# A change to a kernel

A Trainium2 kernel in raw Bass. Each change is traced through the code before it is run; then its result is given, and at the end why.

## The inputs

The reference program's inputs, by name, type and shape:

~~~text
x: float32 [1024, 512]
src: int32 [16384]
dst: int32 [16384]
L0_gnn_W: float32 [512, 512]
L0_gnn_b: float32 [512]
L0_ffn_router_w: float32 [512, 8]
L0_ffn_router_b: float32 [8]
L0_ffn_w1: float32 [8, 512, 1024]
L0_ffn_b1: float32 [8, 1024]
L0_ffn_wg: float32 [8, 1024, 1024]
L0_ffn_bg: float32 [8, 1024]
L0_ffn_wv: float32 [8, 1024, 1024]
L0_ffn_bv: float32 [8, 1024]
L0_ffn_w2: float32 [8, 1024, 512]
L0_ffn_b2: float32 [8, 512]
L1_gnn_wc: float32 [512, 512]
L1_gnn_wn: float32 [512, 512]
L1_gnn_bias: float32 [512]
L1_ffn_Wr: float32 [512, 8]
L1_ffn_br: float32 [8]
L1_ffn_W1: float32 [8, 512, 256]
L1_ffn_W2: float32 [8, 512, 256]
L1_ffn_W3: float32 [8, 256, 512]
~~~

## The kernel

This version passes the check below. Parts that the changes do not touch are left out, as marked.

~~~python
import concourse.bass as bass
from concourse import mybir
from contextlib import ExitStack
def gnn_moe_two_layer_kernel(
    nc, x, src, dst, gnn0_w, gnn0_b, router0_w, router0_b, w1, b1, wg, bg, wv, bv, w2, b2,
    wc, wn, gnn1_b, router1_w, router1_b, e1_w1, e1_w2, e1_w3, out,
):
    f32, bf16, f16, i32 = mybir.dt.float32, mybir.dt.bfloat16, mybir.dt.float16, mybir.dt.int32
    ALU = mybir.AluOpType
    ACT = mybir.ActivationFunctionType
    AX = mybir.AxisListType.X
    ds = bass.ds
    P = 128
    T, D = x.shape
    NT = T // P
    DK = D // P
    EDGES = src.shape[0]
    CG = 4
    NG = EDGES // (CG * P)
    E, _, H = w1.shape
    HK = H // P
    HALF = 512
    H1 = e1_w1.shape[2]
    HK1 = H1 // P
    SLOTS0 = 2 * T // P + E + 1
    SLOTS1 = T // P + E + 1
    NOH = 2
    EPS = 1e-5
    BIG = 1e30
    SPLIT = 2048.0
    W_UP, H_UP, G_UP = 512.0, 4.0, 1.0 / 16
    PIECE = 1024
    W1P, WGP, WVP, W2P = DK * H // PIECE, HK * H // PIECE, HK * H // PIECE, HK * D // PIECE
    UPP, DOWNP = W1P + WGP, WVP + W2P
    EP = UPP + DOWNP
    RING = 6
    ctx = ExitStack()
    with ctx:
        def sb(name, shape, dt=f32):
            return ctx.enter_context(nc.sbuf_tensor(name, shape, dt))
        def sem(name):
            return ctx.enter_context(nc.semaphore(name))
        def dram(name, shape, dt=f32):
            return nc.dram_tensor(name, shape, dt, kind="Internal").ap()
        counts_d = dram("edge_counts", [2, NT, P, T], f16)
        x_saved = dram("x_saved", [T, D])
        slots0_x = dram("slots0_x", [SLOTS0 * P, D])
        slots0_y = dram("slots0_y", [SLOTS0 * P, D])
        slots1_x = dram("slots1_x", [SLOTS1 * P, D])
        slots1_y = dram("slots1_y", [SLOTS1 * P, D])
        X = sb("X", [P, NT, D])
        SPARE = 3 * PIECE // 2
        U = sb("U", [P, (2 * UPP + DOWNP) * PIECE + SPARE])
        R = sb("R", [P, 9216])
        def region(at, *shape, dt=f32):
            n = 1
            for m in shape:
                n *= m
            words = n if dt in (f32, i32) else n // 2
            v = R[:, at:at + words]
            if dt != f32:
                v = v.bitcast(dt)
            if len(shape) == 2:
                v = v.rearrange("p (a b) -> p a b", a=shape[0])
            if len(shape) == 3:
                v = v.rearrange("p (a b c) -> p a b c", a=shape[0], b=shape[1])
            return v
        UH = U[:, :].bitcast(f16)
        UP0, UP1, DOWN = 0, UPP, 2 * UPP
        def place(block):
            return block * PIECE + (SPARE if block >= UP1 else 0)
        def half(block, low, cols):
            second = (1 - low) if UP1 <= block < DOWN else low
            at = 2 * place(block) + second * PIECE
            return UH[:, at + cols.start:at + cols.stop]
        X_flat = X[:, :, :].rearrange("p i d -> p (i d)")
        ring = [X_flat[:, r * PIECE:(r + 1) * PIECE] for r in range(4)] + [region(4096, PIECE), region(4096 + PIECE, PIECE)]
        W1_AT, WG_AT = (UP0, UP1 + WGP), (UP0 + W1P, UP1)
        def up_group(q, g):
            n = UPP // 3
            return (list(range(UP0 + g * n, UP0 + (g + 1) * n)), list(range(UP1 + UPP - 1 - g * n, UP1 + UPP - 1 - (g + 1) * n, -1)))[q]
        def raw_piece(q, block):
            at = place(block) + (1 - 2 * q) * SPARE
            return U[:, at:at + PIECE]
        def load_up(eng, q, g, e):
            blocks = sorted(up_group(q, g))
            w, first = (w1, blocks[0] - W1_AT[q]) if g == 0 else (wg, blocks[0] - WG_AT[q])
            part = w[ds(e, 1), first * P:(first + len(blocks)) * P, :].rearrange("a (k p) c -> p (a k) c", p=P)
            at = place(blocks[0]) + (1 - 2 * q) * SPARE
            to = U[:, at:at + len(blocks) * PIECE].rearrange("p (k c) -> p k c", c=PIECE)
            eng.dma_start(to, part).then_inc(up_in[g], 16)
        half_flat = U[:, 0:UPP * PIECE].bitcast(f16)
        CAB = half_flat[:, 0:2 * NT * T].rearrange("p (m s) -> p m s", s=T)
        wv_flat = U[:, place(DOWN):place(DOWN + WVP)]
        AT = wv_flat[:, 0:NT * T // 2].bitcast(f16).rearrange("p (t s) -> p t s", t=NT)
        split_flat = wv_flat[:, NT * T // 2:NT * T // 2 + NT * D].bitcast(f16)
        XA = split_flat[:, 0:NT * D].rearrange("p (i d) -> p i d", i=NT)
        XB = split_flat[:, NT * D:2 * NT * D].rearrange("p (i d) -> p i d", i=NT)
        w2_flat = U[:, place(DOWN + WVP):place(DOWN + DOWNP)]
        MT = w2_flat.rearrange("p (k t) -> p k t", k=DK)
        XNT = w2_flat.rearrange("p (i k t) -> p i k t", i=NT, k=DK)
        ct_stage = region(0, 2, T)
        ca_stage = region(2048, 2, T, dt=f16)
# ... lines 104 to 109 stand in the diff
        edges_i = region(0, 2, CG * P, dt=i32)[0:NG]
        edges_f = region(1024, 2, CG * P)[0:NG]
        W_raw = region(4352, DK, D)
        WT = region(6400, DK, D)
        bias_bc = region(8448, D)
        iota_h = region(6400, T, dt=f16)
        XN = region(0, NT, D)
        ident = sb("ident", [P, P])
        ones_b = sb("ones_b", [P, P], bf16)
        upper_b = sb("upper_b", [P, P], bf16)
        ones_f = sb("ones_f", [P, 1])
        eps_t = sb("eps_t", [P, 1])
        tile_lo = sb("tile_lo", [P, NT])
        chunk_up = sb("chunk_up", [P, 1])
        chunk_down = sb("chunk_down", [P, 1])
        e_key = sb("e_key", [P, NT, E])
        e_idx = sb("e_idx", [P, NT, E])
        k128 = sb("k128", [P, E, 8])
        before = sb("before", [P, E, E])
        last_tok = sb("last_tok", [P, NT])
        b1T = sb("b1T", [P, E * HK])
        etab = sb("etab", [1, 2 * NT], i32)
        parts = sb("parts", [1, 1], i32)
        rtab = sb("rtab", [1, 2 * E + 1], i32)
        plan = sb("plan", [1, E], i32)
        rtab1 = sb("rtab1", [1, 2 * E + 1], i32)
        expert_of = sb("expert_of", [1, SLOTS1 + 1], i32)
        slot_idx = sb("slot_idx", [P, SLOTS1 + 1, E])
        slot_row = sb("slot_row", [P, SLOTS1 + 1])
        slot_cmp = region(8192, SLOTS1 + 1, E)
        sm = sb("sm", [P, 8, NT])
        mv = sb("mv", [P, NT, 2])
        bst = sb("bst", [P, NT, 6])
        rstd = sb("rstd", [P, NT])
        dinv = sb("dinv", [P, NT])
        wdeg = sb("wdeg", [P, NT])
        dinv_ab = sb("dinv_ab", [P, NT, 2], f16)
        rw_sb = sb("rw_sb", [P, DK, E])
        rb_bc = sb("rb_bc", [P, E])
        rw1_sb = sb("rw1_sb", [P, DK, E])
        rb1_bc = sb("rb1_bc", [P, E])
        rt = region(8704, 6 * NT, E).rearrange("p (a i) e -> p a i e", a=6)
        cmp8 = sb("cmp8", [P, E, 8])
        oh_b = sb("oh_b", [P, NT, E], bf16)
        oh2_b = sb("oh2_b", [P, NT, E], bf16)
        topv = sb("topv", [P, 2, NT])
        gate = sb("gate", [P, 2, NT])
        nexp = sb("nexp", [P, 3, E])
        dest = sb("dest", [P, 2, NT])
        dest_i = sb("dest_i", [P, 2, NT], i32)
        PS = ctx.enter_context(nc.psum_tensor("PS", [P, 8, HALF], f32))
        dve_own, act_own, pool_own, pe_own = sem("dve_own"), sem("act_own"), sem("pool_own"), sem("pe_own")
        own_count = {}
        def after(eng, own, ins):
            own_count[id(own)] = own_count.get(id(own), 0) + 1
            ins.then_inc(own, 1)
            eng.wait_ge(own, own_count[id(own)])
        edges_in, x_in, gnn0_in, r_in, zeros_out = (
            sem(n) for n in "edges_in x_in gnn0_in r_in zeros_out".split())
        up_in = [sem(f"up_in{g}") for g in range(3)]
        ring_in = [sem(f"ring_in{i}") for i in range(RING)]
        hi_done, lo_done = sem("hi_done"), sem("lo_done")
# ... lines 172 to 177 stand in the diff
        cb_made = sem("cb_made")
        counts_out = [sem(f"counts_out{i}") for i in range(2)]
        edge_rows, edge_T_ps, span, span_ps, etab_ready = (
            sem(n) for n in "edge_rows edge_T_ps span span_ps etab_ready".split())
        wt_ps, wt_sb = sem("wt_ps"), sem("wt_sb")
        with nc.Block() as block:
            @block.sync
            def _(sp):
                sp.dma_start(edges_i[:, 0, :], src.rearrange("(k e) -> k e", e=CG * P)).then_inc(edges_in, 16)
                sp.dma_start(edges_i[:, 1, :], dst.rearrange("(k e) -> k e", e=CG * P)).then_inc(edges_in, 16)
                sp.dma_start(W_raw, gnn0_w.rearrange("(o p) d -> p o d", p=P)).then_inc(gnn0_in, 16)
                sp.dma_start(b1_rows[:, :], b1.rearrange("e (j p) -> (e j) p", p=P)).then_inc(gnn0_in, 16)
                sp.dma_start(X[:, :, :], x.rearrange("(i p) d -> p i d", p=P)).then_inc(x_in, 16)
                sp.dma_start(bias_bc, gnn0_b.rearrange("(a d) -> a d", a=1).broadcast_to([P, D])).then_inc(gnn0_in, 16)
                for r_sb, rb, r_dram, rb_dram in ((rw_sb, rb_bc, router0_w, router0_b),
                                                  (rw1_sb, rb1_bc, router1_w, router1_b)):
                    sp.dma_start(r_sb[:, :, :], r_dram.rearrange("(k p) e -> p k e", p=P)).then_inc(r_in, 16)
                    sp.dma_start(rb[:, :], rb_dram.rearrange("(a e) -> a e", a=1).broadcast_to([P, E])).then_inc(r_in, 16)
                sp.wait_ge(consts_ready, 1)
                zeros = zero_b.bitcast(f32).rearrange("p (a d) -> p a d", a=1)
                for slots, n in ((slots0_x, SLOTS0), (slots1_x, SLOTS1)):
                    sp.dma_start(slots.rearrange("(p s) d -> p (s d)", p=P).rearrange("p (m c) -> p m c", c=D // 2),
                                 zeros.broadcast_to([P, 2 * n, D // 2])).then_inc(zeros_out, 16)
                for t in range(NT):
                    sp.wait_ge(counts_copied, t + 1)
                    sp.dma_start(counts_d[0, t], ca_stage[:, t % 2, :]).then_inc(counts_out[t % 2], 16)
                    sp.wait_ge(cb_made, t + 1)
                    sp.dma_start(counts_d[1, t], cb_stage[:, t % 2, :]).then_inc(counts_out[t % 2], 16)
                    if t == 0:
                        for e in range(2):
                            for g in range(3 - e):
                                load_up(sp, e, g, e)
                for i in range(2):
                    sp.wait_ge(counts_out[i], 32 * (NT // 2))
                sp.wait_ge(zeros_out, 32)
            @block.gpsimd
            def _(pool):
                def own(ins):
                    after(pool, pool_own, ins)
                own(nc.gpsimd.memset(ident[:, :], 0.0))
                own(nc.gpsimd.affine_select(out=ident[:, :], in_=ident[:, :], compare_op=ALU.not_equal, fill=1.0,
                                            base=0, pattern=[[-1, P]], channel_multiplier=1))
                own(nc.gpsimd.iota(tile_lo[:, :], [[P, NT]], base=0, channel_multiplier=0,
                                   allow_small_or_imprecise_dtypes=True))
                own(nc.gpsimd.iota(chunk_up[:, :], [[0, 1]], base=1, channel_multiplier=1,
                                   allow_small_or_imprecise_dtypes=True))
                own(nc.gpsimd.iota(chunk_down[:, :], [[0, 1]], base=NG, channel_multiplier=-1,
                                   allow_small_or_imprecise_dtypes=True))
                own(nc.gpsimd.memset(zero_b, 0.0))
                nc.gpsimd.iota(iota_h[:, :], [[1, T]], base=0, channel_multiplier=0,
                               allow_small_or_imprecise_dtypes=True).then_inc(consts_ready, 1)
                own(nc.gpsimd.memset(ones_b[:, :], 1.0))
                own(nc.gpsimd.memset(ones_f[:, :], 1.0))
                own(nc.gpsimd.memset(eps_t[:, :], EPS))
                own(nc.gpsimd.affine_select(out=upper_b[:, :], in_=ones_b[:, :], compare_op=ALU.is_gt, fill=0.0,
                                            base=0, pattern=[[1, P]], channel_multiplier=-1))
                own(nc.gpsimd.iota(e_key[:, :, :], [[0, NT], [-1, E]], base=E, channel_multiplier=0,
                                   allow_small_or_imprecise_dtypes=True))
                own(nc.gpsimd.iota(e_idx[:, :, :], [[0, NT], [1, E]], base=0, channel_multiplier=0,
                                   allow_small_or_imprecise_dtypes=True))
                own(nc.gpsimd.iota(k128[:, :, :], [[0, E], [P, 8]], base=P, channel_multiplier=0,
                                   allow_small_or_imprecise_dtypes=True))
                own(nc.gpsimd.memset(before[:, :, :], 1.0))
                own(nc.gpsimd.affine_select(out=before[:, :, :], in_=before[:, :, :], compare_op=ALU.is_gt, fill=0.0,
                                            base=0, pattern=[[1, E], [-1, E]], channel_multiplier=0))
                own(nc.gpsimd.iota(slot_idx[:, :, :], [[1, SLOTS1 + 1], [0, E]], base=0, channel_multiplier=0,
                                   allow_small_or_imprecise_dtypes=True))
                own(nc.gpsimd.memset(last_tok[:, :], 0.0))
                own(nc.gpsimd.affine_select(out=last_tok[:, :], in_=last_tok[:, :], compare_op=ALU.not_equal, fill=1.0,
                                            base=-(T - 1), pattern=[[P, NT]], channel_multiplier=1))
                for t in range(NT):
                    pool.wait_ge(counts_copied, t + 1)
                    if t >= 2:
                        pool.wait_ge(counts_out[t % 2], 32 * (t // 2))
                    nc.gpsimd.tensor_tensor(cb_stage[:, t % 2, :], ct_stage[:, t % 2, :], ca_stage[:, t % 2, :],
                                            ALU.subtract).then_inc(cb_made, 1)
                    own(nc.gpsimd.tensor_scalar(AT[:, t, :], ct_stage[:, t % 2, :], 1.0, None, ALU.min))
                    nc.gpsimd.affine_select(out=AT[:, t, t * P:(t + 1) * P], in_=AT[:, t, t * P:(t + 1) * P],
                                            compare_op=ALU.not_equal, fill=1.0, base=0, pattern=[[-1, P]],
                                            channel_multiplier=1).then_inc(at_ready, 1)
            @block.vector
            def _(dve):
                def own(ins):
                    after(dve, dve_own, ins)
                dve.wait_ge(edges_in, 32)
                nc.vector.tensor_copy(edges_f[:, :, :], edges_i[:, :, :]).then_inc(edge_rows, 1)
                dve.wait_ge(edge_rows, 1)
                dve.wait_ge(consts_ready, 1)
                g = slice(0, NG)
                own(nc.vector.tensor_reduce(sm[g, 0, 0:1], edges_f[:, 1, :], AX, ALU.min))
                own(nc.vector.tensor_reduce(sm[g, 0, 1:2], edges_f[:, 1, :], AX, ALU.max))
                own(nc.vector.tensor_scalar(sm[g, 1, :], tile_lo[g, :], sm[g, 0, 1:2], None, ALU.is_le))
                own(nc.vector.tensor_scalar(sm[g, 2, :], tile_lo[g, :], float(P), sm[g, 0, 0:1], ALU.add, ALU.is_gt))
                own(nc.vector.tensor_tensor(sm[g, 1, :], sm[g, 1, :], sm[g, 2, :], ALU.mult))
                nc.vector.tensor_scalar(sm[g, 3, :], sm[g, 1, :], chunk_down[g, 0:1], None, ALU.mult)
                nc.vector.tensor_scalar(sm[g, 4, :], sm[g, 1, :], chunk_up[g, 0:1], None, ALU.mult).then_inc(span, 1)
                dve.wait_ge(edge_T_ps, 1)
                own(nc.vector.tensor_copy(edges_T[:, :, :, :],
                                          PS[:, 0, 0:2 * CG * NG].rearrange("p (a b k) -> p a b k", a=2, b=CG)))
                dve.wait_ge(span_ps, 1)
                own(nc.vector.tensor_reduce(sm[0:NT, 5, 0:1], PS[0:NT, 1, 0:NG], AX, ALU.max))
                own(nc.vector.tensor_reduce(sm[0:NT, 6, 0:1], PS[0:NT, 1, NG:2 * NG], AX, ALU.max))
                own(nc.vector.tensor_scalar(sm[0:NT, 5, 0:1], sm[0:NT, 5, 0:1], -1.0, float(NG), ALU.mult, ALU.add))
# ... lines 281 to 286 stand in the diff
                for t in range(NT):
                    first = dve.value_load(etab[0:1, t:t + 1], min_val=0, max_val=NG - 1)
                    n = dve.value_load(etab[0:1, NT + t:NT + t + 1], min_val=1, max_val=NG)
                    with dve.Fori(0, n) as j:
                        k = nc.s_assert_within(first + j, 0, NG - 1,
                                               skip_runtime_bounds_check_because="a span ends at the last group")
# ... lines 293 to 304 stand in the diff
                pe.wait_ge(consts_ready, 1)
                pe.wait_ge(edge_rows, 1)
                for m in range(2 * CG):
                    last = nc.tensor.transpose(PS[:, 0, m * NG:(m + 1) * NG], edges_f[:, m // CG, m % CG * P:(m % CG + 1) * P],
                                               ident[0:NG, 0:NG])
                last.then_inc(edge_T_ps, 1)
                pe.wait_ge(span, 1)
                nc.tensor.transpose(PS[0:NT, 1, 0:NG], sm[0:NG, 3, :], ident[0:NG, 0:NG])
                nc.tensor.transpose(PS[0:NT, 1, NG:2 * NG], sm[0:NG, 4, :], ident[0:NG, 0:NG]).then_inc(span_ps, 1)
                pe.wait_ge(span, 2)
                nc.tensor.matmul(PS[0:1, 1, 256:256 + NT], sm[0:NT, 5, 0:1], ident[0:NT, 0:NT], start=True, stop=True)
# ... lines 316 to 321 stand in the diff
                        pe.wait_ge(counts_copied, t - 1)
                    acc = [PS[:, 2 + 2 * (t % 2) + b, :] for b in range(2)]
                    for b in range(2):
                        last = nc.tensor.matmul(acc[b], zero_b[:, 0:P], zero_b[:, :], start=True, stop=False,
# ... lines 326 to 344 stand in the diff
                        act.wait_ge(at_ready, t - 1)
                    counts = PS[:, 2 + 2 * (t % 2):4 + 2 * (t % 2), :].rearrange("p a b -> p (a b)")
                    nc.scalar.activation(ct_stage[:, t % 2, :], counts, ACT.Copy)
                    nc.scalar.activation(ca_stage[:, t % 2, :], counts, ACT.Copy).then_inc(counts_copied, 1)
        def norm_stats(own, act_ready, act_done, gathered=False):
            for i in range(0 if gathered else NT):
                nc.vector.bn_stats(bst[:, i, :], X[:, i, :])
            own(nc.vector.tensor_copy(sm[:, 7, 0:1], ones_f[:, :]))
            for i in range(NT):
                last = nc.vector.bn_aggr(mv[:, i, :], bst[:, i, :])
            last.then_inc(act_ready, 1)
        stats0, std0 = sem("stats0"), sem("std0")
        deg_ps, deg_sb, dinv_ready = sem("deg_ps"), sem("deg_sb"), sem("dinv_ready")
        xn_ready, xa_ready = sem("xn_ready"), sem("xa_ready")
        wdeg_ps, xs_ready, mt_ps, mt_sb, out_ps, out_done = (
            sem(n) for n in "wdeg_ps xs_ready mt_ps mt_sb out_ps out_done".split())
        with nc.Block() as block:
            @block.tensor
            def _(pe):
                for i in range(NT):
                    for c in range(NT):
                        last = nc.tensor.matmul(PS[:, 0, i:i + 1], AT[:, c, i * P:(i + 1) * P], ones_b[:, 0:1],
                                                start=(c == 0), stop=(c == NT - 1))
                last.then_inc(deg_ps, 1)
                pe.wait_ge(gnn0_in, 48)
                for dk in range(DK):
                    for o in range(DK):
                        last = nc.tensor.transpose(PS[:, 4 + dk, o * P:(o + 1) * P],
                                                   W_raw[:, o, dk * P:(dk + 1) * P], ident[:, :])
                    last.then_inc(wt_ps, 1)
                pe.wait_ge(gnn0_in, 48)
                nc.tensor.transpose(PS[:, 2, 0:E * HK], b1_rows[:, :], ident[0:E * HK, 0:E * HK]).then_inc(wt_ps, 1)
                pe.wait_ge(dinv_ready, 1)
                for i in range(NT):
                    for c in range(NT):
                        last = nc.tensor.matmul(PS[:, 1, 2 * i:2 * i + 2], AT[:, c, i * P:(i + 1) * P], dinv_ab[:, c, :],
                                                start=(c == 0), stop=(c == NT - 1))
                last.then_inc(wdeg_ps, 1)
                pe.wait_ge(xs_ready, NT)
                for g in range(2 * DK):
                    dk, rh = g // 2, g % 2
                    if g >= 2:
                        pe.wait_ge(mt_sb, g - 1)
                    else:
                        pe.wait_ge(wt_sb, DK + 1)
                    for m, part in enumerate((XA, XB)):
                        for c in range(NT):
                            last = nc.tensor.matmul(PS[:, 2 + g % 2, :], part[:, c, dk * P:(dk + 1) * P],
                                                    AT[:, c, rh * HALF:(rh + 1) * HALF], start=(m == 0 and c == 0),
                                                    stop=(m == 1 and c == NT - 1))
                    last.then_inc(mt_ps, 1)
                pe.wait_ge(mt_sb, 2 * DK)
                for i in range(NT):
                    if i >= 2:
                        pe.wait_ge(out_done, i - 1)
                    for dk in range(DK):
                        last = nc.tensor.matmul(PS[:, 4 + i % 2, :], MT[:, dk, i * P:(i + 1) * P], WT[:, dk, :],
                                                start=(dk == 0), stop=(dk == DK - 1))
                    last.then_inc(out_ps, 1)
            @block.vector
            def _(dve):
                def own(ins):
                    after(dve, dve_own, ins)
                dve.wait_ge(x_in, 16)
                norm_stats(own, stats0, std0)
                dve.wait_ge(deg_ps, 1)
                nc.vector.tensor_copy(sm[:, 0, :], PS[:, 0, 0:NT]).then_inc(deg_sb, 1)
                dve.wait_ge(std0, 2)
                nc.vector.reciprocal(rstd[:, :], sm[:, 1, :])
                own(nc.vector.reciprocal(dinv[:, :], sm[:, 2, :]))
                own(nc.vector.scalar_tensor_tensor(rstd[:, :], rstd[:, :], SPLIT, dinv[:, :], ALU.mult, ALU.mult))
                own(nc.vector.tensor_scalar(dinv_ab[:, :, 0], dinv[:, :], SPLIT, None, ALU.mult))
                nc.vector.scalar_tensor_tensor(dinv_ab[:, :, 1], dinv[:, :], SPLIT, dinv_ab[:, :, 0], ALU.mult,
                                               ALU.subtract).then_inc(dinv_ready, 1)
                for i in range(NT + 1):
                    if i < NT:
                        nc.vector.tensor_scalar(XN[:, i, :], X[:, i, :], mv[:, i, 0:1], rstd[:, i:i + 1],
                                                ALU.subtract, ALU.mult).then_inc(xn_ready, 1)
                    if i >= 1:
                        dve.wait_ge(xa_ready, i)
# ... lines 425 to 437 left out
            def _(act):
                act.wait_ge(stats0, 1)
                nc.scalar.activation(sm[:, 1, :], mv[:, :, 1], ACT.Sqrt, bias=eps_t[:, 0:1]).then_inc(std0, 1)
# ... lines 441 to 446 left out
                nc.scalar.activation(b1T[:, :], PS[:, 2, 0:E * HK], ACT.Copy, scale=H_UP).then_inc(wt_sb, 1)
# ... lines 448 to 450 left out
                for g in range(2 * DK):
                    dk, rh = g // 2, g % 2
                    act.wait_ge(mt_ps, g + 1)
                    nc.scalar.activation(MT[:, dk, rh * HALF:(rh + 1) * HALF], PS[:, 2 + g % 2, :], ACT.Copy,
                                         scale=1.0 / SPLIT).then_inc(mt_sb, 1)
# ... lines 456 to 459 left out
        class Norm:
            def __init__(self, n):
                self.stats, self.std, self.normed = sem(f"stats_{n}"), sem(f"std_{n}"), sem(f"normed_{n}")
                self.xnt_ps, self.xnt_sb = sem(f"xnt_ps_{n}"), sem(f"xnt_sb_{n}")
        class Routing(Norm):
            def __init__(self, n):
                super().__init__(n)
                self.logits_ps, self.exp_in, self.exp_out = sem(f"logits_ps_{n}"), sem(f"exp_in_{n}"), sem(f"exp_out_{n}")
                self.mask_ready, self.pos_ps, self.dest_ready = sem(f"mask_ready_{n}"), sem(f"pos_ps_{n}"), sem(f"dest_ready_{n}")
                self.pairs_ready, self.pairs_ps, self.scattered = sem(f"pairs_ready_{n}"), sem(f"pairs_ps_{n}"), sem(f"scattered_{n}")
# ... lines 470 to 478 left out
        def norm_std(act, r):
            act.wait_ge(r.stats, 1)
            nc.scalar.activation(sm[:, 1, :], mv[:, :, 1], ACT.Sqrt, bias=eps_t[:, 0:1]).then_inc(r.std, 1)
# ... lines 482 to 503 left out
        def top_two(own):
            for k in range(2):
                vals = rt[:, 0] if k == 0 else rt[:, 3]
                own(nc.vector.tensor_reduce(topv[:, k, :], vals, AX, ALU.max))
                own(nc.vector.tensor_tensor(rt[:, 4], vals, spread(topv[:, k, :], P, NT, E), ALU.is_equal))
                own(nc.vector.tensor_tensor(rt[:, 4], rt[:, 4], e_key[:, :, :], ALU.mult))
                own(nc.vector.tensor_reduce(sm[:, 0, :], rt[:, 4], AX, ALU.max))
                own(nc.vector.tensor_tensor(rt[:, 1 + k], rt[:, 4], spread(sm[:, 0, :], P, NT, E), ALU.is_equal))
# ... lines 512 to 548 left out
        hT = region(0, 2, HK, P, dt=f16)
        gated = region(1024, H)
        gT = region(2048, 2, HK, P, dt=f16)
        bg_bc = region(6144, H)
        bv_bc = region(7168, H)
        b2_bc = region(8192, D)
        x_slot = region(3072, D)
        xT = region(3584, 2, DK, P, dt=f16)
        y_slot = region(8704, D)
        def load_down(eng, e, i):
            w, rows, first = (wv, P, i) if i < WVP else (w2, 2 * P, i - WVP)
            part = w[ds(e, 1), first * rows:(first + 1) * rows, :].rearrange("a (k p) c -> p (a k) c", p=P)
            to = ring[i % RING].rearrange("p (k c) -> p k c", k=rows // P)
            eng.dma_start(to, part).then_inc(ring_in[i % RING], 16)
        def split_high(piece, block):
            nc.scalar.activation(half(block, 0, range(PIECE)), piece, ACT.Copy, scale=W_UP).then_inc(hi_done, 1)
# ... lines 565 to 603 left out
                def own(ins):
                    after(dve, dve_own, ins)
# ... lines 606 to 653 left out
        (h_ps, xtr_ps, xT_high, xT_ready, h_biased, hT_high, hT_ready, g_ps, v_ps, g_biased, silu_done, v_ready,
         gated_ready, gtr_ps, gT_high, gT_ready, y_ps, y_free, y_sb, y_stored, xg_in) = (
            sem(n) for n in "h_ps xtr_ps xT_high xT_ready h_biased hT_high hT_ready g_ps v_ps g_biased silu_done "
                            "v_ready gated_ready gtr_ps gT_high gT_ready y_ps y_free y_sb y_stored xg_in".split())
        all_stored, counts_in = sem("all_stored"), sem("counts_in")
        y_filled = sem("y_filled")
        def slots_of(eng, tab, e):
            n = eng.value_load(tab[0:1, ds(e, 1)], min_val=1, max_val=NT)
            base = eng.value_load(tab[0:1, ds(E + e, 1)], min_val=0, max_val=SLOTS0 - 3)
            return n, base
        def plan_of(eng, e):
            word = eng.value_load(plan[0:1, ds(e, 1)], min_val=0, max_val=SLOTS0 << 16)
            def field(shift, low, high):
                return nc.s_assert_within(eng.snap((word >> shift) & 15) if shift < 16 else eng.snap(word >> shift), low, high,
                                          skip_runtime_bounds_check_because="route0 packs it so")
            n, base, last = field(12, 1, NT), field(16, 0, SLOTS0 - 3), field(0, 0, 15)
            return n, base, (eng.snap(last & 8), field(8, 0, 15), field(4, 0, 15), last)
        def bank_blocks(bank):
            return PS[:, bank, :].rearrange("p (k t) -> p k t", k=HALF // P)
        with nc.Block() as block:
            @block.sync
            def _(sp):
# ... lines 676 to 681 left out
                total = sp.value_load(rtab[0:1, 2 * E:2 * E + 1], min_val=E, max_val=SLOTS0 - 2)
                with sp.Fori(0, total) as s:
                    sp.sem_inc(y_filled, 16)
                with sp.Fori(total, SLOTS0) as s:
                    sp.dma_start(slots0_y[ds(s * P, P), :], slots0_x[ds(s * P, P), :]).then_inc(y_filled, 16)
                sp.wait_ge(y_filled, SLOTS0 * 16)
                def load_expert(e, q, done):
                    down_pieces(e, range(RING))
                    sp.wait_ge(g_biased, done * 2)
                    sp.dma_start(bg_bc, bg[ds(e, 1), :].broadcast_to([P, H])).then_inc(bias_in, 16)
                    sp.wait_ge(v_ready, done * 2)
                    sp.dma_start(bv_bc, bv[ds(e, 1), :].broadcast_to([P, H])).then_inc(bias_in, 16)
# ... lines 694 to 697 left out
                    sp.dma_start(b2_bc, b2[ds(e, 1), :].broadcast_to([P, D])).then_inc(b2_in, 16)
# ... lines 699 to 701 left out
                with sp.Fori(0, (E - 2) // 2) as pair:
                    for q in (1, 0):
                        e = pair * 2 + (2 - q)
                        done = sp.value_load(rtab[0:1, ds(E + e, 1)], min_val=1, max_val=SLOTS0 - 2)
                        load_expert(e, q, done)
                done = sp.value_load(rtab[0:1, 2 * E - 1:2 * E], min_val=1, max_val=SLOTS0 - 2)
# ... lines 708 to 713 left out
            def _(pool):
                total = pool.value_load(rtab[0:1, 2 * E:2 * E + 1], min_val=E, max_val=SLOTS0 - 2)
                pool.dma_start(x_slot, slots0_x[0:P, :]).then_inc(xg_in, 16)
                with pool.Fori(1, total + 2) as s:
                    pool.wait_ge(xtr_ps, s)
                    pool.dma_start(x_slot, slots0_x[ds(s * P, P), :]).then_inc(xg_in, 16)
            @block.tensor
            def _(pe):
# ... lines 722 to 731 left out
                def gate_or_value(first, n, bank, done, halfway=None):
                    pairs = [(lambda a, k=k: hT[:, a, k, :],
                              lambda b, k=k: half(first + k, b, range(n * HALF, (n + 1) * HALF))) for k in range(HK)]
# ... lines 735 to 738 left out
                def gated_transposes(n):
                    for k in range(4):
                        at = n * HALF + k * P
                        last = nc.tensor.transpose(PS[:, 2 * n, k * P:(k + 1) * P], gated[:, at:at + P], ident[:, :])
# ... lines 743 to 757 left out
                with pe.Fori(0, E // 2) as pair:
                    for q in range(2):
                        e = pair * 2 + q
                        n, base, (_, _, _, last_slot) = plan_of(pe, e)
                        with pe.Fori(0, n) as j:
# ... lines 763 to 794 left out
            def _(dve):
# ... lines 796 to 799 left out
                def hidden_whole(e, s):
                    for h in range(2):
                        dve.wait_ge(h_ps, s * 2 + 1 + h)
                        bias = b1T[:, ds(e * HK + h * 4, 4)].rearrange("p (k a) -> p k a", a=1)
                        nc.vector.scalar_tensor_tensor(bank_blocks(h), bank_blocks(h),
                                                       H_UP / (W_UP * SPLIT), bias.broadcast_to([P, 4, P]),
# ... lines 806 to 817 left out
                dve.sem_inc(y_free, 1)
# ... lines 819 to 823 left out
                with dve.Fori(0, E // 2) as pair:
                    for q in range(2):
# ... lines 826 to 839 left out
                        with dve.Fori(0, n) as j:
# ... lines 841 to 855 left out
                            with dve.If(j == times[3]):
                                hidden_whole(nc.s_assert_within(
                                    e + 1, 1, E - 1, skip_runtime_bounds_check_because="not for the last expert"), s + 1)
# ... lines 859 to 871 left out
                            dve.sem_inc(y_free, 1)
            @block.scalar
            def _(act):
                def high_of_x():
                    nc.scalar.activation(xT[:, 0, :, :], PS[:, 7, :].rearrange("p (k t) -> p k t", k=DK),
                                         ACT.Copy, scale=SPLIT).then_inc(xT_high, 1)
                nc.scalar.activation(sm[:, 7, 0:1], eps_t[:, 0:1], ACT.Silu)
                act.sem_inc(y_stored, 16)
# ... lines 880 to 886 left out
                def high_of_gated(s, h):
                    act.wait_ge(gtr_ps, s * 2 + 1 + h)
                    k = slice(4 * h, 4 * h + 4)
                    nc.scalar.activation(gT[:, 0, k, :], PS[:, 2 * h, :].rearrange("p (k t) -> p k t", k=4),
                                         ACT.Copy, scale=G_UP).then_inc(gT_high, 1)
# ... lines 892 to 895 left out
                with act.Fori(0, E // 2) as pair:
                    for q in range(2):
# ... lines 898 to 902 left out
                        with act.Fori(0, n) as j:
                            s = nc.s_assert_within(base + j, 0, SLOTS0 - 3,
                                                   skip_runtime_bounds_check_because="the slots in use are fewer")
# ... lines 906 to 922 left out
                            act.dma_start(slots0_y[ds(s * P, P), :], y_slot).then_inc(y_stored, 16)
                total = act.value_load(rtab[0:1, 2 * E:2 * E + 1], min_val=E, max_val=SLOTS0 - 2)
                act.wait_ge(y_stored, total * 16 + 16)
                act.sem_inc(all_stored, 1)
# ... lines 927 to 930 left out
        XA1 = half_flat[:, 2 * NT * T:2 * NT * T + NT * D].rearrange("p (i d) -> p i d", i=NT)
        XB1 = half_flat[:, 2 * NT * T + NT * D:2 * NT * T + 2 * NT * D].rearrange("p (i d) -> p i d", i=NT)
        W12 = U[:, 0:E * DK * 2 * H1].rearrange("p (e k h) -> p e k h", e=E, k=DK)
        W3 = U[:, E * DK * 2 * H1:E * (DK * 2 * H1 + HK1 * D)].rearrange("p (e k d) -> p e k d", e=E, k=HK1)
        wc_sb = region(4096, DK, D)
        wn_sb = region(6144, DK, D)
        bias1_bc = region(8192, D)
        picked_in = [sem(f"picked_in{i}") for i in range(NT)]
        gnn1_in, mix1_in = (sem(n) for n in "gnn1_in mix1_in".split())
        indeg_ps, ut_ps, ut_sb, out1_ps, out1_done = (
            sem(n) for n in "indeg_ps ut_ps ut_sb out1_ps out1_done".split())
        mid = Norm("mid")
        cb_ready, cb_ps, parts_ready, ut_part = (sem(n) for n in "cb_ready cb_ps parts_ready ut_part".split())
        parts_f = rt[:, 0, 0, :]
        any_left = rt[:, 1, 0, 0:1]
        abs_out = half_flat[:, 2 * NT * T:3 * NT * T]
        zeros_f = region(8960, HALF // 2)
        zeros_h = region(8960, HALF, dt=bf16)
        with nc.Block() as block:
# ... lines 950 to 965 left out
                def own(ins):
                    after(dve, dve_own, ins)
# ... lines 968 to 995 left out
            def _(pe):
# ... lines 997 to 1007 left out
                n_parts = pe.value_load(parts[0:1, 0:1], min_val=1, max_val=2)
                pe.wait_ge(xs_ready, 2 * NT)
                for g in range(2 * DK):
# ... lines 1011 to 1015 left out
                    with pe.Fori(0, n_parts) as m:
                        for x_part in (XA1, XB1):
                            for c in range(NT):
                                last = nc.tensor.matmul(PS[:, 2 + g % 2, :], x_part[:, c, dk * P:(dk + 1) * P],
                                                        CAB[:, ds(m * NT + c, 1), rh * HALF:(rh + 1) * HALF], start=False,
# ... lines 1021 to 1023 left out
                    pe.sem_inc(ut_ps, 1)
# ... lines 1025 to 1038 left out
            def _(act):
                act.wait_ge(counts_in, 16)
                nc.scalar.activation(abs_out, CAB[:, NT:2 * NT, :].rearrange("p t s -> p (t s)"), ACT.Abs,
                                     accum_out=any_left[:, 0:1]).then_inc(cb_ready, 1)
                norm_std(act, mid)
                for i in range(NT):
                    act.wait_ge(mid.normed, i + 1)
                    nc.scalar.activation(XA1[:, i, :], XN[:, i, :], ACT.Copy, scale=SPLIT).then_inc(xa_ready, 1)
                xnt_copies(act, mid, XNT1)
                for g in range(2 * DK):
                    dk, rh = g // 2, g % 2
                    act.wait_ge(ut_ps, g + 1)
                    nc.scalar.activation(MT[:, dk, rh * HALF:(rh + 1) * HALF], PS[:, 2 + g % 2, :], ACT.Copy,
                                         scale=1.0 / SPLIT).then_inc(ut_sb, 1)
# ... lines 1053 to 1055 left out
        with nc.Block() as block:
# ... lines 1057 to 1064 left out
            def _(dve):
                def own(ins):
                    after(dve, dve_own, ins)
# ... lines 1068 to 1082 left out
                own(nc.vector.tensor_scalar(nexp[:, 0:2, :], nexp[:, 0:2, :], float(T), None, ALU.is_ge))
# ... lines 1084 to 1092 left out
                own(nc.vector.tensor_tensor(rt[:, 5], e_idx[:, :, :], spread(sm[:, 0, :], P, NT, E), ALU.is_equal))
# ... lines 1094 to 1125 left out
        x1_slot = region(4096, D)
        x1T = region(4608, DK, P)
        y1_slot = region(5120, D)
        left = region(5632, H1)
        act_in = region(5888, H1)
        act_out = region(6144, H1)
        aT = region(6400, HK1, P)
        (ab_ps, x1tr_ps, x1T_ready, left_ready, prod_ready, gelu_done, atr_ps, aT_ready, y1_ps, y1_sb,
         y1_stored, x1_in) = (
            sem(n) for n in "ab_ps x1tr_ps x1T_ready left_ready prod_ready gelu_done atr_ps aT_ready y1_ps y1_sb "
                            "y1_stored x1_in".split())
        with nc.Block() as block:
            @block.sync
            def _(sp):
                total = sp.value_load(rtab1[0:1, 2 * E:2 * E + 1], min_val=E, max_val=SLOTS1 - 2)
                sp.sem_inc(y1_stored, 16)
                with sp.Fori(0, total) as s:
                    sp.wait_ge(y1_sb, s + 2)
                    sp.dma_start(slots1_y[ds(s * P, P), :], y1_slot).then_inc(y1_stored, 16)
                    sp.sem_inc(y_filled, 16)
                with sp.Fori(total, SLOTS1) as s:
                    sp.dma_start(slots1_y[ds(s * P, P), :], slots1_x[ds(s * P, P), :]).then_inc(y_filled, 16)
                sp.wait_ge(y_filled, (SLOTS0 + SLOTS1) * 16)
                sp.wait_ge(y1_stored, total * 16 + 16)
                sp.sem_inc(all_stored, 1)
            @block.gpsimd
            def _(pool):
                total = pool.value_load(rtab1[0:1, 2 * E:2 * E + 1], min_val=E, max_val=SLOTS1 - 2)
                pool.dma_start(x1_slot, slots1_x[0:P, :]).then_inc(x1_in, 16)
                with pool.Fori(1, total + 2) as s:
                    pool.wait_ge(x1tr_ps, s)
                    pool.dma_start(x1_slot, slots1_x[ds(s * P, P), :]).then_inc(x1_in, 16)
            @block.tensor
            def _(pe):
# ... lines 1160 to 1163 left out
                def up(e, s):
                    for k in range(DK):
                        last = nc.tensor.matmul(PS[:, ds(s % 2 + 4, 1), :], x1T[:, k, :], W12[:, ds(e, 1), k, :],
# ... lines 1167 to 1175 left out
                total = pe.value_load(rtab1[0:1, 2 * E:2 * E + 1], min_val=E, max_val=SLOTS1 - 2)
                with pe.Fori(0, total) as s:
                    here = pe.value_load(expert_of[0:1, ds(s, 1)], min_val=0, max_val=E - 1)
                    ahead = pe.value_load(expert_of[0:1, ds(s + 1, 1)], min_val=0, max_val=E - 1)
# ... lines 1180 to 1189 left out
                    for k in range(HK1):
                        last = nc.tensor.matmul(PS[:, 2, :], aT[:, k, :], W3[:, ds(here, 1), k, :],
# ... lines 1192 to 1194 left out
            def _(dve):
# ... lines 1196 to 1202 left out
                total = dve.value_load(rtab1[0:1, 2 * E:2 * E + 1], min_val=E, max_val=SLOTS1 - 2)
                with dve.Fori(0, total) as s:
                    dve.wait_ge(ab_ps, s + 1)
                    nc.vector.tensor_copy(left, PS[:, ds(s % 2 + 4, 1), 0:H1]).then_inc(left_ready, 1)
                    dve.wait_ge(left_ready, s + 1)
                    nc.vector.tensor_tensor(act_in, PS[:, ds(s % 2 + 4, 1), H1:2 * H1], left, ALU.mult).then_inc(prod_ready, 1)
# ... lines 1209 to 1214 left out
            def _(act):
                nc.scalar.activation(sm[:, 7, 0:1], eps_t[:, 0:1], ACT.Gelu)
                act.sem_inc(y1_sb, 1)
                total = act.value_load(rtab1[0:1, 2 * E:2 * E + 1], min_val=E, max_val=SLOTS1 - 2)
                with act.Fori(0, total) as s:
# ... lines 1220 to 1224 left out
        final_x, stored = sem("final_x"), sem("stored")
# ... lines 1226 to 1234 left out
                def own(ins):
                    after(dve, dve_own, ins)
# ... lines 1237 to 1270 left out
~~~

## The check

Each version is built for the chip and then run in the instruction-level simulator with its race detector on. The run must end, and the outputs must be finite and agree with the reference within bounds. A version can fail by a data race, a semaphore race, a deadlock, NaN or inf, wrong values, a read of memory that it has not written, or a refusal by the build. The simulator fills memory that was never written with NaN and refuses most reads of bytes that still belong to an earlier tile. The race detector takes semaphore waits and drains, with what follows from them, as order. Queue order serves between TensorE's matmuls and transposes, except in the row-tile case below; on another engine it does not order a compute instruction's write after an earlier compute instruction's read, whatever the distance. It also counts as data races, when nothing orders them, two engines on one PSUM bank and 32-partition quadrant, reads included; two matmuls from different row tiles of one tiling mode into one bank and quadrant; and two Pool instructions in which different Q7 cores both read or both write the same 16 partitions, the cores being counted from each operand's start partition. A wait on an engine's compute instruction covers its earlier compute instructions. Most reads of SBUF or PSUM bytes last written under another tensor's name are refused, padding included.

## Change 1, to the kernel above

~~~diff
--- before.py
+++ after.py
@@ -104,6 +104,8 @@
         cb_stage = split_flat[:, 0:2 * T].rearrange("p (a s) -> p a s", a=2)
         oh_src = w2_flat[:, 0:NOH * CG * T // 2].bitcast(bf16).rearrange("p (a b n) -> p a b n", a=NOH, b=CG)
         oh_dst = region(3072, NOH, CG, P, dt=bf16)
+        last_neg = region(4224, NG)
+        distance = region(7168, T, dt=f16)
         edges_T = region(3584, 2, CG, NG)
         b1_rows = region(3840, P)[0:E * HK]
         zero_b = region(3968, HALF, dt=bf16)
@@ -172,6 +174,7 @@
         bias_in, b2_in = sem("bias_in"), sem("b2_in")
         x_moved = sem("x_moved")
         consts_ready = sem("consts_ready")
+        oh_last = sem("oh_last")
         oh_free = [sem(f"oh_free{t}") for t in range(NT)]
         oh_ready = [sem(f"oh_ready{t}") for t in range(NT)]
         counts_copied, at_ready = sem("counts_copied"), sem("at_ready")
@@ -281,6 +284,7 @@
                 own(nc.vector.tensor_scalar(sm[0:NT, 5, 0:1], sm[0:NT, 5, 0:1], float(NG - 1), None, ALU.min))
                 own(nc.vector.tensor_tensor(sm[0:NT, 6, 0:1], sm[0:NT, 6, 0:1], sm[0:NT, 5, 0:1], ALU.subtract))
                 nc.vector.tensor_scalar(sm[0:NT, 6, 0:1], sm[0:NT, 6, 0:1], 1.0, None, ALU.max).then_inc(span, 1)
+                own(nc.vector.tensor_scalar(last_neg[:, :], edges_T[:, 0, CG - 1, :], -1.0, None, ALU.mult))
                 dve.wait_ge(span_ps, 2)
                 nc.vector.tensor_copy(etab[0:1, :], PS[0:1, 1, 256:256 + 2 * NT]).then_inc(etab_ready, 1)
                 dve.wait_ge(etab_ready, 1)
@@ -293,12 +297,13 @@
                         dve.wait_ge(oh_free[t], j + 1)
                         buf = dve.snap(j % NOH)
                         for c in range(CG):
-                            nc.vector.tensor_scalar(oh_dst[:, ds(buf, 1), c, :],
+                            last = nc.vector.tensor_scalar(oh_dst[:, ds(buf, 1), c, :],
                                                     iota_h[:, t * P:(t + 1) * P].rearrange("p (a n) -> p a n", a=1),
                                                     edges_T[:, 1, c, ds(k, 1)], None, ALU.is_equal)
-                            last = nc.vector.tensor_scalar(oh_src[:, ds(buf, 1), c, :],
-                                                           iota_h[:, :].rearrange("p (a n) -> p a n", a=1),
-                                                           edges_T[:, 0, c, ds(k, 1)], None, ALU.is_equal)
+                            if c < CG - 1:
+                                last = nc.vector.tensor_scalar(oh_src[:, ds(buf, 1), c, :],
+                                                               iota_h[:, :].rearrange("p (a n) -> p a n", a=1),
+                                                               edges_T[:, 0, c, ds(k, 1)], None, ALU.is_equal)
                         last.then_inc(oh_ready[t], 1)
             @block.tensor
             def _(pe):
@@ -316,6 +321,7 @@
                 nc.tensor.matmul(PS[0:1, 1, 256 + NT:256 + 2 * NT], sm[0:NT, 6, 0:1], ident[0:NT, 0:NT],
                                  start=True, stop=True).then_inc(span_ps, 1)
                 pe.wait_ge(etab_ready, 1)
+                gone = 0
                 for t in range(NT):
                     n = pe.value_load(etab[0:1, NT + t:NT + t + 1], min_val=1, max_val=NG)
                     if t >= 2:
@@ -326,19 +332,34 @@
                                                 skip_group_check=True)
                     last.then_inc(oh_free[t], NOH)
                     with pe.Fori(0, n) as j:
+                        buf = pe.snap(j % NOH)
                         pe.wait_ge(oh_ready[t], j + 1)
-                        buf = pe.snap(j % NOH)
+                        pe.wait_ge(oh_last, j + (gone + 1))
                         for c in range(CG):
                             for b in range(2):
                                 last = nc.tensor.matmul(acc[b], oh_dst[:, ds(buf, 1), c, :],
                                                         oh_src[:, ds(buf, 1), c, b * HALF:(b + 1) * HALF], start=False,
                                                         stop=True, skip_group_check=True)
                         last.then_inc(oh_free[t], 1)
+                    gone = pe.snap(gone + n)
             @block.scalar
             def _(act):
                 act.wait_ge(etab_ready, 1)
+                gone = 0
                 for t in range(NT):
+                    first = act.value_load(etab[0:1, t:t + 1], min_val=0, max_val=NG - 1)
                     n = act.value_load(etab[0:1, NT + t:NT + t + 1], min_val=1, max_val=NG)
+                    with act.Fori(0, n) as j:
+                        k = nc.s_assert_within(first + j, 0, NG - 1,
+                                               skip_runtime_bounds_check_because="a span ends at the last group")
+                        act.wait_ge(oh_free[t], j + 1)
+                        buf = act.snap(j % NOH)
+                        nc.scalar.activation(distance[:, :], iota_h[:, :], ACT.Abs, bias=last_neg[:, ds(k, 1)]
+                                             ).then_inc(act_own, 1)
+                        act.wait_ge(act_own, j + (gone + 1))
+                        nc.scalar.activation(oh_src[:, ds(buf, 1), CG - 1, :].rearrange("p a n -> p (a n)"), distance[:, :],
+                                             ACT.Relu, bias=ones_f[:, 0:1], scale=-1.0).then_inc(oh_last, 1)
+                    gone = act.snap(gone + n)
                     act.wait_ge(oh_free[t], n + NOH)
                     if t >= 2:
                         act.wait_ge(counts_out[t % 2], 32 * (t // 2))
~~~

### Trace

1. The diff, hunk by hunk.
 - Hunk 1 adds two views of `R`: `last_neg = region(4224, NG)` (f32) and `distance = region(7168, T, dt=f16)`.
 - Hunk 2 adds semaphore `oh_last`.
 - Hunk 3 adds a DVE write of `last_neg` from `edges_T[:, 0, CG - 1, :]`, behind `own`.
 - Hunk 4 stops DVE from writing `oh_src` at c = 3. `last` is then the c = 3 `oh_dst` compare.
 - Hunk 5 starts `gone = 0` on PE.
 - Hunk 6 moves `buf`, adds the PE wait on `oh_last`, and accumulates `gone`. On ACT it adds a loop with an Abs into `distance`, a wait on `act_own`, and a Relu into `oh_src` c = 3 whose bias is `ones_f[:, 0:1]`.

2. Space in `R`, in words. PS banks of HALF = 512 with two banks of `acc` covering T give T = 1024, and NT = 8. `oh_dst` holds 2*4*128 bf16, words 3072 to 3584. `edges_T` holds 8*NG words from 3584, and `b1_rows` starts at 3840, so NG is at most 32. `zero_b` covers 3968 to 4224. `last_neg` covers 4224 to at most 4256, below `W_raw` at 4352. `iota_h` covers 6400 to 6912 and `distance` 7168 to 7680. `WT` spans 6400 to 8448, but it belongs to the next Block, as its transposes and `wt_ps` show. `ct_stage` and `ca_stage` end at 3072. No live view is overlapped, and every view is of the tensor `R`, so the name rule holds.

3. Values. For integers i and s up to 1023, |i - s| is exact in f16. `Relu(-1.0 * distance + 1)` gives 1 at distance 0 and 0 elsewhere, so it equals the `is_equal` result. The operands are SBUF with `[P, 1]` biases, which the Trainium skill's ScalarE page allows for ACTIVATE. The numbers are right if the accesses are ordered.

4. Is `last_neg` ready for ACT? DVE writes it, waits on `dve_own`, later copies `etab` and increments `etab_ready`. ACT begins with `act.wait_ge(etab_ready, 1)`. `edges_T` was itself written behind `own`. The added write is ordered before every ACT read.

5. Is `iota_h` ready for ACT? Pool writes it and increments `consts_ready`. DVE waits for `consts_ready` 1 before the work that ends in `etab_ready`. That chain reaches ACT, so this read is closed.

6. Who writes `ones_f`, and is that ordered before the Relu? Pool order is: `iota_h` with `.then_inc(consts_ready, 1)`, then `own(memset(ones_b))`, then `own(nc.gpsimd.memset(ones_f[:, :], 1.0))`. The memset of `ones_f` comes after the instruction that carries `consts_ready`. Its own increment goes to `pool_own`, and in this Block only Pool waits on that.
 ACT's waits before its first Relu are `etab_ready` 1, `oh_free[0]` 1 and `act_own` 1. `etab_ready` comes from DVE, which waited on `edges_in`, `edge_rows`, `consts_ready`, `edge_T_ps` and `span_ps`. `oh_free[0]` comes from PE, which waited on `consts_ready`, `edge_rows`, `span` and `etab_ready`. None of these is a later Pool increment. The next Pool signals, `cb_made` and `at_ready`, come only after `counts_copied`, which ACT raises after this loop. No printed line orders the memset before the read. In the passing code the printed read of `ones_f` is in `norm_stats`, called in the following Block. This is an unordered write and read on two engines, whatever the timing.

7. `distance` within a trip, t = 0, j = 0: Abs writes and increments `act_own` to 1, and the wait is for `j + (gone + 1)` = 1. Then Relu reads, so read after write is closed. For t = 1 with n = 3 at t = 0, `gone` is 3 and the wait at j = 0 is 4, the fourth Abs. The last trip follows the same count.

8. `distance` across trips: does trip 1's Abs follow trip 0's Relu read? Relu 0 increments `oh_last`. ACT itself never waits on `oh_last`. Trip 1 waits `oh_free[0]` for 2. PE raised that by NOH = 2 at the zeroing matmuls, before any use of `oh_last`. The `act_own` wait of 1 covers only Abs 0. So Abs 1 overwrites `distance` after Relu 0's read with nothing between, and the detector does not take ACT queue order for a write after an earlier read.
 At j = 2 the wait is 3, which needs PE's group 0, and that needs `oh_last` 1. It covers Relu 0 but not Relu 1, so the gap remains one trip wide. At n = 1, the closing `act.wait_ge(oh_free[t], n + NOH)` orders the Relu before the next tile. The fault needs a span of at least two groups; the etab bounds allow up to NG.

9. `oh_src` reuse. Buffer 0 is written again at j = 2 after `oh_free` 3, which follows the matmuls that read it. PE waits for both `oh_ready[t]` j + 1 and `oh_last` j + gone + 1 before its reads. DVE's increment on the c = 3 `oh_dst` compare also covers its earlier compares. Across tiles, the zeroing matmuls' increment comes after the previous tile's matmuls in PE order, so the new tile cannot overwrite early.

10. Deadlock? Both producers wait only on `oh_free[t]`, initially 2. PE needs one of each for group j. For j = 0, 1 and n - 1 the counts needed are 1, 2 and n, all reachable. ACT's final wait of n + 2 is met after n groups. `gone` is advanced once per tile on both engines. The cycle is sound.

11. Semaphores. `oh_last` and `act_own` are each raised here by ACT alone, in order. The raw increments of `act_own` are not in `own_count`. The printed parts show no `after` on `act_own`, so no finding rests on it.

12. Weighing. The `ones_f` access has no ordering edge in any schedule and is met at the first Relu. The reuse of `distance` follows as soon as a tile has two groups. Values, space and wait counts hold up. The forecast is a data race, first on `ones_f` between the Pool memset and the ACT bias read, with the ACT write after read on `distance` behind it.

Verdict before the run: it fails with a data race (chance of passing: 4 in 100).

### Result

The version failed with a data race.

~~~text
RaceCondition: Single-core race (core 0)
READ(ones_f) without proper synchronization with prior op WRITE(ones_f) which is Pool instruction #14, but this READ is only synchronized with Pool instructions through #12.
Prior Instruction I-124 :  PL Memset wait:S[pool_own]>=7 out=[dt.float32@ones_f_set:[[1, 128], [1, 1]]] mode=Const constant=1065353216  update:S[pool_own]++1
Current Instruction I-2272 : ACT Activation out=[dt.bfloat16@U_set:R[Activation_tmp_2270][[76800, 128], [1, 1024]]] in=[dt.float16@R_set+14336:[[18432, 128], [1, 1024]], dt.float32@ones_f_set:[[1, 128], [1, 1]], -1, 0] func=ActivationFunctionType.Relu  update:S[oh_last]++1
~~~

## Trying a fix

Step 6 found this fault: the message's WRITE is Pool #14, the `ones_f` memset behind `pool_own` 7, while the Relu's READ is synchronized only through Pool #12. The memset must precede the `consts_ready` increment. Step 8's gap on `distance` needs a wait on `oh_last` after each Relu.

~~~diff
--- before.py
+++ after.py
@@ -228,8 +228,8 @@
                                    allow_small_or_imprecise_dtypes=True))
                 own(nc.gpsimd.memset(zero_b, 0.0))
+                own(nc.gpsimd.memset(ones_f[:, :], 1.0))
                 nc.gpsimd.iota(iota_h[:, :], [[1, T]], base=0, channel_multiplier=0,
                                allow_small_or_imprecise_dtypes=True).then_inc(consts_ready, 1)
                 own(nc.gpsimd.memset(ones_b[:, :], 1.0))
-                own(nc.gpsimd.memset(ones_f[:, :], 1.0))
                 own(nc.gpsimd.memset(eps_t[:, :], EPS))
                 own(nc.gpsimd.affine_select(out=upper_b[:, :], in_=ones_b[:, :], compare_op=ALU.is_gt, fill=0.0,
@@ -360,4 +360,5 @@
                         nc.scalar.activation(oh_src[:, ds(buf, 1), CG - 1, :].rearrange("p a n -> p (a n)"), distance[:, :],
                                              ACT.Relu, bias=ones_f[:, 0:1], scale=-1.0).then_inc(oh_last, 1)
+                        act.wait_ge(oh_last, j + (gone + 1))
                     gone = act.snap(gone + n)
                     act.wait_ge(oh_free[t], n + NOH)
~~~

The memset now comes before the `iota_h` instruction, so `consts_ready`, DVE and `etab_ready` carry it to ACT. The new wait counts exactly the Relus issued so far, so the next Abs follows the last read of `distance`, and no other engine is needed to meet it. The number of `own` calls on Pool is unchanged. The remaining risk is a left-out `after` on `act_own`, whose count would ignore the raw increments; that seems unlikely. Chance of passing: 87 in 100.

The patched version passed the check.

The pass confirms that no unordered `ones_f` read remains and that the new wait does not deadlock; the patched version was not run on a chip. Both edits cure by real order. No run tested either edit alone. "must precede" and "after each Relu" are too strong: a later Pool signal awaited by ACT, or a wait before Abs, would also do. The `act_own` remark guessed at left-out lines.

## Why change 1 failed

By the check's rule, a wait on an engine's compute instruction covers that instruction and its earlier compute instructions, never a later one. In the passing kernel the printed reader of `ones_f` is `norm_stats`, in the next Block; the Block boundary likely protected it.

The order is missing on a chip too, and the Trainium skill's architecture page calls unsynchronised access to the same memory a real hazard. Whether stale bytes would ever be read is not run.

The trace in hindsight. The forecast was right, and step 6 decided it by following ACT's waits back: the only Pool signal behind them is `consts_ready`, raised before the memset.

Step 10 is false in "Both producers wait only on `oh_free[t]`": ACT's loop also waits on `act_own` for `j + (gone + 1)`. Its own Abs meets that wait, so the no-deadlock conclusion stands.

Step 8's second race, on `distance`, was not reported, and its failure is not run. The patched version closes it: `act.wait_ge(oh_last, j + (gone + 1))` stands after the Relu. At j = 0 in tile 0 that is 1, which Relu 0 alone meets, so the Abs of j = 1 follows its read. PE's wait on `oh_last` is unchanged.

To carry over. When a change adds a read of a constant on another engine, or moves one earlier, find the constant's own write and check that the reader's waits lead back, directly or through other engines, to a signal that the writing engine raises on that write, on a later compute instruction, or behind its own wait or drain that covers the write. For a scratch tile rewritten each trip, also look for waits that order the new write after the previous read, directly or through other engines, even when ACT does both.
